# A change to a kernel

A Trainium2 kernel in raw Bass. Each change is traced through the code before it is run; then its result is given, and at the end why.

## The inputs

From the reference program:

~~~python
kernel_name = 'mk_sandwich_d1_jaxref_r8_e8cfbd'
_drawn_inputs = setup_inputs
def setup_inputs(seed: int=0):
    np.random.seed(seed)
    _w = jnp.asarray
    def _L0_attn_setup():
        import jax, jax.numpy as jnp
        import numpy as np
        NUM_HEADS = 16
        key = jax.random.key(seed)
        ks = jax.random.split(key, 11)
        B, S, D = (4, 128, 128)
        M = 128
        hd = D // NUM_HEADS
        s = 0.02
        return {'x': jax.random.normal(ks[0], (B, S, D), jnp.float32), 'Wq': jax.random.normal(ks[1], (D, D), jnp.float32) * s, 'bq': jax.random.normal(ks[2], (D,), jnp.float32) * s, 'Wk': jax.random.normal(ks[3], (D, D), jnp.float32) * s, 'bk': jax.random.normal(ks[4], (D,), jnp.float32) * s, 'Wv': jax.random.normal(ks[5], (D, D), jnp.float32) * s, 'bv': jax.random.normal(ks[6], (D,), jnp.float32) * s, 'Wo': jax.random.normal(ks[7], (D, D), jnp.float32) * s, 'bo': jax.random.normal(ks[8], (D,), jnp.float32) * s, 'rel_k': jax.random.normal(ks[9], (2 * M + 1, hd), jnp.float32), 'rel_v': jax.random.normal(ks[10], (2 * M + 1, hd), jnp.float32)}
    _L0_attn_in = _L0_attn_setup()
    def _L0_ffn_setup():
        import jax, jax.numpy as jnp
        import numpy as np
        E = 16
        H = 128
        F = 256
        TOP_K = 1
        B, S = (2, 128)
        key = jax.random.key(seed)
        ks = jax.random.split(key, 7)
        s = 0.02
        return {'hidden_states': jax.random.normal(ks[0], (B, S, H), jnp.float32), 'w_router': jax.random.normal(ks[1], (E, H), jnp.float32) * s, 'gate_up_proj': jax.random.normal(ks[2], (E, H, 2 * F), jnp.float32) * s, 'down_proj': jax.random.normal(ks[3], (E, F, H), jnp.float32) * s, 'w_gate': jax.random.normal(ks[4], (F, H), jnp.float32) * s, 'w_up': jax.random.normal(ks[5], (F, H), jnp.float32) * s, 'w_down': jax.random.normal(ks[6], (H, F), jnp.float32) * s}
    _L0_ffn_in = _L0_ffn_setup()
    _d = {'L0_attn_x': _L0_attn_in['x'], 'L0_attn_Wq': _L0_attn_in['Wq'], 'L0_attn_bq': _L0_attn_in['bq'], 'L0_attn_Wk': _L0_attn_in['Wk'], 'L0_attn_bk': _L0_attn_in['bk'], 'L0_attn_Wv': _L0_attn_in['Wv'], 'L0_attn_bv': _L0_attn_in['bv'], 'L0_attn_Wo': _L0_attn_in['Wo'], 'L0_attn_bo': _L0_attn_in['bo'], 'L0_attn_rel_k': _L0_attn_in['rel_k'], 'L0_attn_rel_v': _L0_attn_in['rel_v'], 'L0_ffn_w_router': _L0_ffn_in['w_router'], 'L0_ffn_gate_up_proj': _L0_ffn_in['gate_up_proj'], 'L0_ffn_down_proj': _L0_ffn_in['down_proj'], 'L0_ffn_w_gate': _L0_ffn_in['w_gate'], 'L0_ffn_w_up': _L0_ffn_in['w_up'], 'L0_ffn_w_down': _L0_ffn_in['w_down']}
    _x0 = _d['L0_attn_x']
    _d['L0_attn_x'] = jax.random.normal(jax.random.fold_in(jax.random.key(seed), 1), (16, 512, 128), dtype=_x0.dtype)
    del _x0
    return _d
def setup_inputs(seed=0):
    import zlib
    import numpy as np
    out = dict(_drawn_inputs(seed))
    spreads = {}
    factors = {'L0_attn_bq': 3.688, 'L0_attn_Wk': 4.338, 'L0_attn_bk': 8.0}
    for name, (base, spread) in spreads.items():
        noise = np.random.default_rng([zlib.crc32(name.encode()), seed]).standard_normal(out[name].shape)
        drawn = base * np.exp(spread * noise) if base else spread * noise
        out[name] = jnp.asarray(drawn.astype(out[name].dtype))
    for name, factor in factors.items():
        out[name] = (out[name] * factor).astype(out[name].dtype)
    return out
~~~

## The kernel

This version passes the check below. Parts that the changes do not touch are left out, as marked.

~~~python
# ... lines 1 to 4 stand in the diff
F32 = mybir.dt.float32
F16 = mybir.dt.float16
I32 = mybir.dt.int32
U32 = mybir.dt.uint32
ACT = mybir.ActivationFunctionType
ALU = mybir.AluOpType
AX = mybir.AxisListType
B, S, D = 16, 512, 128
H, HD = 16, 8
M = 128
NP = B // 2
P = 128
NT = S // P
E, F = 16, 256
TOK = B * S
TILES = TOK // P
UNITS = 2 * NP
SORTED = TILES + E
EPS = 1e-5
NU, NS, NB = 4, 4, 8
TERMS = ((0, 0), (0, 1), (1, 0))
ROWS_TERM = 3 * HD
ROWS_HEAD = ROWS_TERM + 2
ROWS_REL = NU * ROWS_TERM
ROWS_CON = 4 * ROWS_HEAD
NE8 = 8
SLOTS = 2 * NT * NT * NS
# ... lines 32 to 38 left out
NEAR_BLOCKS = ((0, 2), (0, 3), (1, 4), (2, 4))
NEAR_OUT = (2 * P, P, 0, 0)
Z_W, Z_0 = 384, 255
def attention(nc, out, x, Wq, bq, Wk, bk, Wv, bv, Wo, bo, rel_k, rel_v, w_router, gate_up, down, w_gate, w_up, w_down):
    ctx = ExitStack()
    outer = ExitStack()
    def dram(name, shape, dt):
        return nc.dram_tensor(name, shape, dt, kind="Internal").ap()
# ... lines 47 to 54 left out
    xs_d = dram("xs_d", [SORTED * P, ROW], F32)
    ysh_d = dram("ysh_d", [SORTED * P, D], F32)
    x2T_d = dram("x2T_d", [UNITS, P, S], F32)
    with outer:
        def osb(name, shape, dt):
            return outer.enter_context(nc.sbuf_tensor(name, shape, dt))
        ident = osb("ident", [P, P], F32)
        sgu = osb("sgu", [P, 2 * F], F32)
        sdn = osb("sdn", [P, 2, D], F32)
        ones = osb("ones", [P, P], F32)
        iota_e = osb("iota_e", [P, E], F32)
        owner = osb("owner", [P, E], F32)
        WE = osb("WE", [P, E, 2 * F + 2 * D], F32)
        c15 = osb("c15", [P, NT], F32)
# ... lines 69 to 76 stand in the diff
    if k == 1:
        return eng.tensor_scalar(root[:].bitcast(I32), half[:].bitcast(I32), 1, None, ALU.logical_shift_right)
    return eng.tensor_scalar(root[:].bitcast(I32), root[:].bitcast(I32), -1.0, float(0x5F3759DF - (1 << 22)), ALU.mult, ALU.add)
def newton_step(eng, k, root, half, tmp, c15):
    if k % 4 == 0:
        return eng.tensor_tensor(tmp[:], root[:], root[:], ALU.mult)
    if k % 4 == 1:
        return eng.tensor_tensor(tmp[:], tmp[:], half[:], ALU.mult)
    if k % 4 == 2:
        return eng.tensor_tensor(tmp[:], c15[:], tmp[:], ALU.subtract)
    return eng.tensor_tensor(root[:], root[:], tmp[:], ALU.mult)
def attention_phase(nc, ctx, a):
    (x, Wq, bq, Wk, bk, Wv, bv, Wo, bo, rel_k, rel_v, w_router, w_gate, w_up, w_down) = (
        a[n] for n in "x Wq bq Wk bk Wv bv Wo bo rel_k rel_v w_router w_gate w_up w_down".split())
# ... lines 91 to 103 stand in the diff
    kb = sb("kb", [P, 3])
    vb = sb("vb", [P, 3, P])
    bo_s = sb("bo_s", [P, P])
# ... lines 107 to 118 stand in the diff
    we32 = WE[:].rearrange("p e n -> p (e n)")
    we16 = we32.bitcast(F16)
    n16 = NE8 * H * 32
    Qb = [we16[:, n16 * r:n16 * (r + 1)].rearrange("p (e h q) -> p e h q", e=NE8, h=H) for r in range(2)]
# ... lines 123 to 151 left out
    var2 = sb("var2", [P, NT])
    rstd2 = sb("rstd2", [P, NT])
    rtmp2 = sb("rtmp2", [P, NT])
# ... lines 155 to 182 left out
    unit_act = [w_flat[r][:, 4 * S:6 * S].rearrange("p (c n) -> p c n", c=2) for r in range(2)]
    unit_h = [w_flat[1][:, 2 * S * r:2 * S * (r + 1)].rearrange("p (c n) -> p c n", c=2) for r in range(2)]
    unit_y = [w_flat[r % 2][:, S * (6 + r // 2):S * (7 + r // 2)].rearrange("p (t d) -> p t d", t=NT) for r in range(4)]
    sc = [pb(f"sc{r}", [P, S]) for r in range(2)]
# ... lines 187 to 192 stand in the diff
             "qc_ld0 qc_ld1 kc_ld0 kc_ld1 kc_ld2 kc_ld3 s_done exp_done pv_done pv_ev rel_ev o_st "
             "o_ld o_step O_rdy op_ps ln_step x1_done xn2_done x2T_ps x2T_ev lg_ps lg_read lg_ev "
             "dve_passed pool_passed sp_passed root root2 top_step sg_done number_step sg_step xs_done oh_rdy cnt_ps cnt_read al_step spot_rdy z_st "
             "x2T_st unit_ld0 unit_ld1 unit_ld2 unit_ld3 unit_gu unit_silu unit_hid unit_dn unit_out unit_st0 unit_st1 unit_st2 unit_st3")
    s = {n: sem(n) for n in names.split()}
# ... lines 198 to 202 left out
    unit_st = [s[f"unit_st{r}"] for r in range(4)]
    def at_least(eng, name, value):
        if not (isinstance(value, int) and value <= 0):
            eng.wait_ge(s[name] if isinstance(name, str) else name, value)
# ... lines 207 to 212 left out
        for half in range(2):
            if slot - 64 * half in PREPARE_PE:
                shared.append(("prepare", half, PREPARE_PE[slot - 64 * half]))
        for half in range(2):
# ... lines 217 to 267 left out
    block = ctx.enter_context(nc.Block(no_gpsimd_drain=True))
    @block.sync
    def _(sp):
# ... lines 271 to 532 left out
        for u in range(4, 11):
            load_unit(u)
        store_x2T(NP - 1, 1)
# ... lines 536 to 541 stand in the diff
            k = in_.shape[0]
            return nc.tensor.transpose(out_, in_, ident[0:k, 0:k])
        def prep(n, b2, step, mix):
            c = 2 * n + b2
            if step == 0:
                pe.wait_ge(s["xn_done"], c + 1)
                for t in range(NT):
                    mm = transpose(mix[:, P * t:P * t + P], xn[:, t, :])
                mm.then_inc(s["xT_ps"], 1)
# ... lines 551 to 555 left out
            else:
                for t in range(NT):
                    mm = nc.tensor.matmul(mix[:, P * t:P * t + P], xnT[:, P * t:P * t + P], wvT[:], start=True, stop=True)
                mm.then_inc(s["v_ps"], 1)
# ... lines 560 to 564 left out
        for n in range(4):
            mm = transpose(sc[0][:, P * n:P * n + P], wraw[n])
        for n in range(4):
            mm = transpose(sc[1][:, P * n:P * n + P], gu_raw[n])
        for n in range(2):
            mm = transpose(mix[1][:, P * n:P * n + P], gu_raw[4 + n])
        mm = transpose(mix[1][:, 2 * P:2 * P + E], wr_raw)
# ... lines 572 to 686 left out
        for step in (1, 2, 3):
# ... lines 688 to 704 left out
        def gates_and_ups(u):
            pe.wait_ge(unit_ld[u % 4], 16 * (u // 4 + 1))
            for c in range(2):
                if u == 0:
                    pe.wait_ge(s["exp_done"], SLOTS * NP)
                    pe.wait_ge(s["pv_ev"], 2 * NT * NP)
                at_least(pe, "unit_hid", 2 * u + c - 1)
                nc.tensor.matmul(sc[c][:], sgu[:, P * c:P * c + P], unit_x[u % 4], start=True, stop=True)
                nc.tensor.matmul(pv[c][:], sgu[:, F + P * c:F + P * c + P], unit_x[u % 4], start=True, stop=True).then_inc(s["unit_gu"], 1)
        def downs(u):
            pe.wait_ge(s["unit_hid"], 2 * u + 2)
            if u == 0:
                pe.wait_ge(s["rel_ev"], 2 * NT * NP)
            at_least(pe, "unit_out", u - 1)
            for t in range(NT):
                for c in range(2):
                    mm = nc.tensor.matmul(rel[u % 2][:, P * t:P * t + P], unit_h[u % 2][:, c, P * t:P * t + P], sdn[:, c, :],
                                          start=(c == 0), stop=(c == 1), skip_group_check=True)
            mm.then_inc(s["unit_dn"], 1)
# ... lines 724 to 728 left out
        pe.wait_ge(s["cnt_read"], 2 * NP - 1)
# ... lines 730 to 733 left out
        finish(NP - 1, 1, 1, mix[0])
        downs(6)
        finish(NP - 1, 1, 2, mix[0])
# ... lines 737 to 746 stand in the diff
            c = 2 * n + b2
            if step == 0:
                act.wait_ge(s["xT_ps"], c + 1)
                at_least(act, "v_ps", c)
                nc.scalar.copy(xnT[:], mix[:]).then_inc(s["xnT_rdy"], 1)
# ... lines 752 to 772 left out
        for dst, src in ((wqT, sc[0][:, 0:P]), (wkT, sc[0][:, P:2 * P]), (wvT, sc[0][:, 2 * P:3 * P]), (woT, sc[0][:, 3 * P:4 * P]),
                         (sgu, sc[1][:]), (sdn, mix[1][:, 0:2 * P]), (wrT, mix[1][:, 2 * P:2 * P + E])):
# ... lines 775 to 792 left out
                at_least(act, "pv_done", SLOTS * i + 8 * (tile - 1))
# ... lines 794 to 799 left out
        def finish(n, b2, step, mix):
            c = 2 * n + b2
            if step == 0:
                act.wait_ge(s["x2T_ps"], c + 1)
                at_least(act, "lg_ps", c)
                at_least(act, "x2T_st", 16 * c)
                nc.scalar.copy(x2T[:], mix[:]).then_inc(s["x2T_ev"], 1)
            else:
                act.wait_ge(s["lg_ev"], c + 1)
                nc.scalar.activation(sg[:], lmax[:], ACT.Exp, scale=-1.0).then_inc(s["sg_done"], 1)
# ... lines 810 to 834 left out
        for step in range(1, 7):
            prep(0, 0, step, mix[0])
        by_head(0, 0, 0, range(H))
        for step in range(2):
            prep(0, 1, step, pv[0])
        by_head(0, 0, 1, range(H))
        for step in range(2, 7):
            prep(0, 1, step, pv[0])
        for half in range(2):
            by_head(0, 1, half, range(H))
        for step in range(7):
# ... lines 846 to 850 left out
        def silu(u):
            for c in range(2):
                act.wait_ge(s["unit_gu"], 2 * u + c + 1)
                at_least(act, "unit_hid", 2 * u + c - 3)
                nc.scalar.activation(unit_act[u % 2][:, c, :], sc[c][:], ACT.Silu).then_inc(s["unit_silu"], 1)
        def copy_y(u):
            act.wait_ge(s["unit_dn"], u + 1)
            at_least(act, unit_st[u % 4], 16 * NT * (u // 4))
            nc.scalar.copy(unit_y[u % 4].rearrange("p t d -> p (t d)"), rel[u % 2][:]).then_inc(s["unit_out"], 1)
# ... lines 860 to 866 left out
        finish(NP - 1, 1, 1, mix[0])
        copy_y(7)
        silu(8)
# ... lines 870 to 876 stand in the diff
        def link(ins):
            count[0] += 1
            ins.then_inc(s["dve_set"], 1)
            dve.wait_ge(s["dve_set"], count[0])
# ... lines 881 to 885 left out
        def moments(src, stats, mean_var, half, rs, base, step, part):
            if part == 0:
                for t in range(NT):
                    ins = nc.vector.bn_stats(stats[:, t, :], src[:, t, :])
                ins.then_inc(s[step], 1)
                return
            dve.wait_ge(s[step], base + 1)
            dve.sem_inc(s["dve_passed"], 1)
            for t in range(NT):
                ins = nc.vector.bn_aggr(mean_var[:, t, :], stats[:, t, :])
            ins.then_inc(s[step], 1)
# ... lines 897 to 899 left out
        def normalize(dst, src, mean_var, rs, root, roots):
            dve.wait_ge(s[root], NEWTON_STEPS * (roots + 1))
            for t in range(NT):
                ins = nc.vector.tensor_scalar(dst[:, t, :], src[:, t, :], mean_var[:, t, 0:1], rs[:, t:t + 1], ALU.subtract, ALU.mult)
            return ins
        def prep(n, b2, step, mix=None):
# ... lines 906 to 922 left out
        for step in range(3):
# ... lines 924 to 1057 left out
            def link(k, ins):
                ins.then_inc(s["al_step"], 1)
# ... lines 1060 to 1067 left out
                vec.tensor_copy(counted[:].rearrange("p a t e -> p (a t e)"), mix[:, 0:2 * NT * E]).then_inc(s["cnt_read"], 1)
# ... lines 1069 to 1152 left out
        for step in range(2):
# ... lines 1154 to 1165 left out
        for half in range(2):
            outputs(NP - 1, NT - 1, half)
        def hidden(u):
            for c in range(2):
                dve.wait_ge(s["unit_silu"], 2 * u + c + 1)
                at_least(dve, "unit_dn", u - 1)
                nc.vector.tensor_tensor(unit_h[u % 2][:, c, :], unit_act[u % 2][:, c, :], pv[c][:], ALU.mult).then_inc(s["unit_hid"], 1)
        last = NP - 1
        hidden_at = {14: 0, PLACE_STEPS: 1}
        for since, part in place_at[0]:
            if since >= SLOTS - FINISH[0]:
                place_tokens(last, 0, part, bank("finish", 0, 3))
                if part in hidden_at:
                    hidden(hidden_at[part])
        for u, steps in ((3, range(0, 6)), (4, range(6, 9)), (5, range(9, 13)), (7, range(13, 16))):
            for earlier in range({3: 2, 4: 4, 5: 5, 7: 6}[u], u + 1):
# ... lines 1182 to 1194 stand in the diff
        pool.memset(ident[:], 0.0).then_inc(ps_, 1)
        pool.memset(ones[:], 1.0).then_inc(ps_, 1)
        pool.wait_ge(ps_, 2)
        pool.affine_select(out=ident[:], in_=ident[:], compare_op=ALU.not_equal, fill=1.0, base=0,
                           pattern=[[-1, P]], channel_multiplier=1).then_inc(ps_, 1)
        pool.affine_select(out=tri, in_=ones[:], compare_op=ALU.is_gt, fill=0.0, base=0,
                           pattern=[[1, P]], channel_multiplier=-1).then_inc(ps_, 1)
        pool.tensor_copy(ones16[:], ones[:]).then_inc(ps_, 1)
        pool.affine_select(out=hmask[:], in_=ones[:, 0:H], compare_op=ALU.is_ge, fill=0.0, base=0,
                           pattern=[[-HD, H]], channel_multiplier=1).then_inc(ps_, 1)
        pool.wait_ge(ps_, 6)
        pool.tensor_copy(tri16[:], tri).then_inc(ps_, 1)
        pool.iota(tau_i[:], [[0, 1]], base=0, channel_multiplier=P).then_inc(ps_, 1)
        pool.affine_select(out=hmask[:], in_=hmask[:], compare_op=ALU.is_ge, fill=0.0, base=HD - 1,
                           pattern=[[HD, H]], channel_multiplier=-1).then_inc(ps_, 1)
        pool.iota(number_i[:], [[S, 2], [P, NT // 2]], base=1, channel_multiplier=1).then_inc(ps_, 1)
# ... lines 1211 to 1251 left out
        def split(n, b2):
            split_high(n, b2)
            split_rest(n, b2)
        def refine(root, ve, tmp, name, n):
            for k in range(NEWTON_STEPS):
                newton_step(pool, k, root, ve, tmp, c15).then_inc(s[name], 1)
                pool.wait_ge(s[name], NEWTON_STEPS * n + k + 1)
# ... lines 1259 to 1262 left out
        def root2(n, half, k):
            c = 2 * n + half
            pool.wait_ge(s["ln_step"], 12 * c + 6 * (k + 1))
            refine(rstd2, var2, rtmp2, "root2", 2 * c + k)
# ... lines 1267 to 1293 left out
        def zeros(buf, value=0.0):
            flat = buf[:].rearrange({5: "p a b c d -> p (a b c d)", 4: "p a b c -> p (a b c)", 3: "p a b -> p (a b)", 2: "p a -> p a"}[len(buf.shape)])
# ... lines 1296 to 1305 left out
        for n in range(3):
            pool.partition_all_reduce(bmax[:, n:n + 1], bnd[:, n:n + 1], P, bass.bass_isa.ReduceOp.max).then_inc(ps_, 1)
        pool.memset(vst[:, :, :, :, HD:HD + 1].rearrange("p a b c o -> p (a b) (c o)"), 1.0).then_inc(z, 1)
        for e in range(E):
            pool.memset(iota_e[:, e:e + 1], float(e - E)).then_inc(z, 1)
# ... lines 1311 to 1319 left out
        def scatter_unit(u):
            pool.wait_ge(s["unit_out"], u + 1)
            pool.wait_ge(s["z_st"], 2 * ZERO_STORES)
# ... lines 1323 to 1341 stand in the diff
BOUNDS_MAX = 13
SCALED = BOUNDS + 7
RPART_READY = SCALED + 7
# ... lines 1345 to 1347 left out
NEWTON_STEPS = 12
PLACE_STEPS = 27
# ... lines 1350 to 1363 left out
BY_HEAD = (1, 10, 6, 14)
OUTPUTS_AT = (5, 8)
FINISH = (85, 24)
# ... lines 1367 to 1639 stand in the diff
_OUTS = [((16, 512, 128), "float32")]
def kernel(**inputs):
    import numpy as _np
# ... lines 1643 to 1652 left out
    for i, (shape, dtype) in enumerate(_OUTS):
# ... lines 1654 to 1659 left out
~~~

## The check

Each version is built for the chip and then run in the instruction-level simulator with its race detector on. The run must end, and the outputs must be finite and agree with the reference within bounds. A version can fail by a data race, a semaphore race, a deadlock, NaN or inf, wrong values, a read of memory that it has not written, or a refusal by the build. The simulator fills memory that was never written with NaN and refuses most reads of bytes that still belong to an earlier tile. The race detector takes semaphore waits and drains, with what follows from them, as order. Queue order serves between TensorE's matmuls and transposes, except in the row-tile case below; on another engine it does not order a compute instruction's write after an earlier compute instruction's read, whatever the distance. It also counts as data races, when nothing orders them, two engines on one PSUM bank and 32-partition quadrant, reads included; two matmuls from different row tiles of one tiling mode into one bank and quadrant; and two Pool instructions in which different Q7 cores both read or both write the same 16 partitions, the cores being counted from each operand's start partition. A wait on an engine's compute instruction covers its earlier compute instructions. Most reads of SBUF or PSUM bytes last written under another tensor's name are refused, padding included.

## Change 1, to the kernel above

~~~diff
--- before.py
+++ after.py
@@ -1,4 +1,5 @@
 from contextlib import ExitStack
+import math
 import concourse.bass as bass
 import numpy as np
 from concourse import mybir
@@ -69,8 +70,6 @@
         moe_sem = {n: outer.enter_context(nc.semaphore(n)) for n in MOE_SEMS.split()}
         with ctx:
             attention_phase(nc, ctx, locals())
-        with ExitStack() as moe_ctx:
-            expert_phase(nc, moe_ctx, locals())
 def root_guess_step(eng, k, mean_var, half, root):
     if k == 0:
         return eng.tensor_scalar(half[:], mean_var[:, :, 1], EPS, 0.5, ALU.add, ALU.mult)
@@ -91,13 +90,19 @@
     (qt_d, qm_d, qn_d, kt_d, vs_d, rvp_d, opv_d, orl_d, xs_d, ysh_d, x2T_d) = (
         a[n] for n in "qt_d qm_d qn_d kt_d vs_d rvp_d opv_d orl_d xs_d ysh_d x2T_d".split())
     ident, sgu, sdn, ones, iota_e, owner, WE, c15 = (a[n] for n in "ident sgu sdn ones iota_e owner WE c15".split())
-    gate_up, down, we_ld, scat = a["gate_up"], a["down"], a["moe_sem"]["we_ld"], a["moe_sem"]["scat"]
+    gate_up, down, out, we_ld, scat = a["gate_up"], a["down"], a["out"], a["moe_sem"]["we_ld"], a["moe_sem"]["scat"]
     def sb(name, shape, dt=F32):
         return ctx.enter_context(nc.sbuf_tensor(name, shape, dt))
     def pb(name, shape, dt=F32):
         return ctx.enter_context(nc.psum_tensor(name, shape, dt))
     def sem(name):
         return ctx.enter_context(nc.semaphore(name))
+    def part_of_shared(start, *shape):
+        n = math.prod(shape)
+        assert start + n <= shared_part.shape[1]
+        names = "abc"[:len(shape)]
+        flat = shared_part[:, start:start + n]
+        return flat if len(shape) == 1 else flat.rearrange(f"p ({' '.join(names)}) -> p {' '.join(names)}", **dict(zip(names[1:], shape[1:])))
     wqT, wkT, wvT, woT = (sb(n, [P, P]) for n in ("wqT", "wkT", "wvT", "woT"))
     wrT = sb("wrT", [P, E])
     bq_s = sb("bq_s", [P, 1])
@@ -107,12 +112,14 @@
     escale = sb("escale", [P, 1])
     Wt = sb("Wt", [ROWS_REL, WT_W + 1], F16)
     Wn = sb("Wn", [P, WN_W + 1], F16)
-    Rv = sb("Rv", [P, Z_W, HD])
     hmask = sb("hmask", [P, H])
-    KC = [sb(f"KC{j}", [ROWS_CON, 2, 4, 2, P], F16) for j in range(NT)]
-    VC = [sb(f"VC{j}", [P, 2, 2, H, 9]) for j in range(NT)]
-    QC = [sb(f"QC{r}", [ROWS_CON, 2, 4, 4, P], F16) for r in range(2)]
-    QT = [sb(f"QT{r}", [ROWS_REL, 2, H, P], F16) for r in range(2)]
+    shared_part = sb("shared_part", [P, 4 * 1024 + 2 * 2048 + 2 * 2048 + 4 * 576 + Z_W * HD])
+    part16 = shared_part[:].bitcast(F16)
+    KC = [part16[0:ROWS_CON, 2048 * j:2048 * j + 2048].rearrange("p (b g v k) -> p b g v k", b=2, g=4, v=2) for j in range(NT)]
+    QC = [part16[0:ROWS_CON, 8192 + 4096 * r:12288 + 4096 * r].rearrange("p (b g h q) -> p b g h q", b=2, g=4, h=4) for r in range(2)]
+    QT = [part16[0:ROWS_REL, 16384 + 4096 * r:20480 + 4096 * r].rearrange("p (b h q) -> p b h q", b=2, h=H) for r in range(2)]
+    VC = [shared_part[:, 12288 + 576 * j:12864 + 576 * j].rearrange("p (b v h n) -> p b v h n", b=2, v=2, h=H) for j in range(NT)]
+    Rv = shared_part[:, 14592:14592 + Z_W * HD].rearrange("p (z d) -> p z d", d=HD)
     w = [sb(f"w{r}", [P, NU, 2, H, 32]) for r in range(2)]
     pv_s = sb("pv_s", [P, 2, 4, P])
     rel_s = sb("rel_s", [P, NU, 2 * H, NB])
@@ -187,6 +194,32 @@
     mix = [pb(f"mix{r}", [P, S]) for r in range(2)]
     pv = [pb(f"pv{r}", [P, S]) for r in range(2)]
     rel = [pb(f"rel{r}", [P, S]) for r in range(2)]
+    we = [part_of_shared(768 * r, 2 * F + 2 * D) for r in range(RING)]
+    srow = [part_of_shared(5376 + 1024 * r, GROUP, D) for r in range(2)]
+    x1g = [part_of_shared(7424 + 1032 * r, GROUP, D + 1) for r in range(2)]
+    ysh = [part_of_shared(9488 + 1024 * r, GROUP, D) for r in range(2)]
+    yg = [part_of_shared(11536 + 1024 * r, GROUP, D) for r in range(2)]
+    og = [part_of_shared(13584 + 1024 * r, GROUP, D) for r in range(2)]
+    hT = [part_of_shared(15632 + 256 * r, 2, P) for r in range(4)]
+    act_s = [part_of_shared(16656 + 256 * r, 2, P) for r in range(2)]
+    sT = [part_of_shared(17168 + 128 * r, P) for r in range(2)]
+    eid_p = sb("eid_p", [P, 1])
+    eid_e = sb("eid_e", [P, E])
+    diag = sb("diag", [P, P])
+    eid = sb("eid", [1, SORTED], I32)
+    pad_i = sb("pad_i", [P, GROUP], I32)
+    pad = sb("pad", [P, GROUP])
+    st3 = [sb(f"st3{r}", [P, GROUP, 6]) for r in range(2)]
+    mv3 = [sb(f"mv3{r}", [P, GROUP, 2]) for r in range(2)]
+    var3, rstd3 = ([sb(f"{n}{r}", [P, GROUP]) for r in range(2)] for n in ("var3_", "rstd3_"))
+    rtmp3 = sb("rtmp3", [P, GROUP])
+    oidx_f = [sb(f"oidx_f{r}", [P, GROUP]) for r in range(2)]
+    oidx = [sb(f"oidx{r}", [P, GROUP], U32) for r in range(2)]
+    gu = [sc[r][:].rearrange("p (c n) -> p c n", c=4) for r in range(2)]
+    tr = [mix[r][:, 0:P] for r in range(2)]
+    y_p = [pv[0][:, 0:D], pv[1][:, 0:D], rel[0][:, 0:D], rel[1][:, 0:D]]
+    m = a["moe_sem"]
+    xs_ld, x1_ld, ysh_ld, out_st = ([m[f"{n}{r}"] for r in range(2)] for n in ("xs_ld", "x1_ld", "ysh_ld", "out_st"))
     names = ("w_ld w_ld2 tab pool_set dve_set act_set pe_set sp_set wt_ld rv_ld zeroed kc_zeroed "
              "x_ld0 x_ld1 xn_step xn_done xT_ps xnT_rdy q_ps q_ev k_ps k_read k_ev v_ps v_ev qsplit ksplit "
              "qs_st qn_st qm_step qm_rdy qm_st ks_st vs_st qb_done qn_ld0 qn_ld1 nat_ps mx_done ms_step ms_done ms_st "
@@ -536,6 +569,34 @@
         for u in range(11, UNITS):
             load_unit(u)
         sp.wait_ge(s["z_st"], 2 * ZERO_STORES)
+        def expert_rows(src, g, c0, c1):
+            return src[P * GROUP * g:P * GROUP * (g + 1), c0:c1].rearrange("(k p) n -> p k n", p=P)
+        def load_rows(g):
+            at_least(sp, m["sT_ps"], GROUP * (g - 1))
+            sp.dma_start(srow[g % 2], expert_rows(xs_d, g, 0, D)).then_inc(xs_ld[g % 2], 16)
+        def load_ysh(g):
+            at_least(sp, m["y_ev"], GROUP * (g - 1))
+            sp.dma_start(ysh[g % 2], expert_rows(ysh_d, g, 0, D)).then_inc(ysh_ld[g % 2], 16)
+        def load_x1(g):
+            at_least(sp, m["out_rdy"], 2 * (g - 1))
+            sp.dma_start(x1g[g % 2], expert_rows(xs_d, g, D, ROW)).then_inc(x1_ld[g % 2], 16)
+        sp.wait_ge(s["s_done"], SLOTS * NP)
+        sp.wait_ge(s["pv_done"], SLOTS * NP)
+        sp.wait_ge(scat, 64 * 2 * NP)
+        for g in range(2):
+            load_rows(g)
+        for r in range(4):
+            sp.wait_ge(unit_st[r], 16 * NT * (UNITS // 4))
+        for g in range(2):
+            load_ysh(g)
+        for g in range(2):
+            load_x1(g)
+        for g in range(2, GROUPS):
+            load_rows(g)
+            load_ysh(g)
+            if g > 2:
+                load_x1(g - 1)
+        load_x1(GROUPS - 1)
     @block.tensor
     def _(pe):
         def transpose(out_, in_):
@@ -737,10 +798,49 @@
         downs(7)
         finish(NP - 1, 1, 3, mix[0])
         gates_and_ups(8)
-        for u in range(9, UNITS):
+        for u in range(9, UNITS - 1):
             gates_and_ups(u)
             downs(u - 1)
+        pe.wait_ge(s["cnt_read"], 2 * NP)
+        pe.wait_ge(m["cnt_step"], 3)
+        nc.tensor.matmul(mix[1][:, 0:P], ones[:], diag[:], start=True, stop=True).then_inc(m["cnt_ps2"], 1)
+        gates_and_ups(UNITS - 1)
+        downs(UNITS - 2)
         downs(UNITS - 1)
+        def transpose_rows(n):
+            g, k = n // GROUP, n % GROUP
+            if k == 0:
+                pe.wait_ge(xs_ld[g % 2], 16 * (g // 2 + 1))
+            if n == 0:
+                pe.wait_ge(m["eid_rdy"], 1)
+            at_least(pe, m["sT_ev"], n - 1)
+            nc.tensor.transpose(tr[n % 2], srow[g % 2][:, k, :], ident[:]).then_inc(m["sT_ps"], 1)
+        def expert_gates(n):
+            pe.wait_ge(m["sT_ev"], n + 1)
+            pe.wait_ge(m["we_done"], n + 1)
+            if n == 0:
+                pe.wait_ge(s["unit_hid"], 2 * UNITS)
+            at_least(pe, m["h_done"], n - 1)
+            for c in range(4):
+                mm = nc.tensor.matmul(gu[n % 2][:, c, :], we[n % RING][:, P * c:P * c + P], sT[n % 2], start=True, stop=True)
+            mm.then_inc(m["gu_ps"], 1)
+        def expert_downs(n):
+            pe.wait_ge(m["h_done"], n + 1)
+            if n == 2:
+                pe.wait_ge(s["unit_out"], UNITS)
+            at_least(pe, m["y_ev"], n - 3)
+            for c in range(2):
+                mm = nc.tensor.matmul(y_p[n % 4], hT[n % 4][:, c, :], we[n % RING][:, 2 * F + D * c:2 * F + D * c + D], start=(c == 0), stop=(c == 1))
+            mm.then_inc(m["y_ps"], 1)
+        transpose_rows(0)
+        for n in range(SORTED):
+            if n < SORTED - 1:
+                transpose_rows(n + 1)
+            expert_gates(n)
+            if n >= 2:
+                expert_downs(n - 2)
+        for n in (SORTED - 2, SORTED - 1):
+            expert_downs(n)
     @block.scalar
     def _(act):
         def prep(n, b2, step, mix):
@@ -870,7 +970,30 @@
         for u in range(9, UNITS):
             silu(u)
             copy_y(u - 1)
+        def expert_weights(n):
+            at_least(act, m["y_ps"], n - RING + 1)
+            e = act.value_load(eid[0:1, n:n + 1], min_val=0, max_val=E - 1)
+            nc.scalar.copy(we[n % RING], WE[:, bass.ds(e, 1), :].rearrange("p o n -> p (o n)")).then_inc(m["we_done"], 1)
+        def copy_rows(n):
+            act.wait_ge(m["sT_ps"], n + 1)
+            at_least(act, m["gu_ps"], n - 1)
+            nc.scalar.copy(sT[n % 2], tr[n % 2]).then_inc(m["sT_ev"], 1)
+        def expert_silu(n):
+            act.wait_ge(m["gu_ps"], n + 1)
+            at_least(act, m["h_done"], n - 1)
+            nc.scalar.activation(act_s[n % 2], gu[n % 2][:, 0:2, :], ACT.Silu).then_inc(m["silu_done"], 1)
+        act.wait_ge(m["we_ld"], 48)
+        act.wait_ge(m["eid_rdy"], 1)
+        for n in range(AHEAD):
+            expert_weights(n)
         copy_y(UNITS - 1)
+        copy_rows(0)
+        for n in range(SORTED):
+            if n < SORTED - 1:
+                copy_rows(n + 1)
+            expert_silu(n)
+            if n + AHEAD < SORTED:
+                expert_weights(n + AHEAD)
     @block.vector
     def _(dve):
         count = [0]
@@ -1182,13 +1305,125 @@
                 hidden(earlier)
             for step in steps:
                 finish(last, 1, step, mix[0])
+            if u in (4, 5):
+                base = NEWTON_STEPS * (2 * (2 * last + 1) + u - 4)
+                dve.wait_ge(s["ln_step"], 12 * (2 * last + 1) + 6 * (u - 3))
+                for k in range(NEWTON_STEPS):
+                    dve.wait_ge(s["root2"], base + k)
+                    newton_step(nc.vector, k, rstd2, var2, rtmp2, c15).then_inc(s["root2"], 1)
         place_tokens(last, 1, 0, mix[0])
         finish(last, 1, 16, mix[0])
+        def expert_ids():
+            dve.wait_ge(s["al_step"], PLACE_STEPS * (2 * NP))
+            nc.vector.scalar_tensor_tensor(out=eid_e[:], in0=iota_e[:], scalar=float(E), in1=owner[:], op0=ALU.add, op1=ALU.mult).then_inc(m["cnt_step"], 1)
+            dve.wait_ge(m["cnt_step"], 1)
+            nc.vector.tensor_reduce(eid_p[:], eid_e[:], AX.X, ALU.add).then_inc(m["cnt_step"], 1)
+            dve.wait_ge(m["cnt_step"], 2)
+            nc.vector.tensor_scalar(diag[:], ident[:], eid_p[:, 0:1], None, ALU.mult).then_inc(m["cnt_step"], 1)
+            dve.wait_ge(m["iotas"], 1)
+            nc.vector.tensor_copy(pad[:], pad_i[:]).then_inc(m["cnt_step"], 1)
+        def expert_ids_read():
+            dve.wait_ge(m["cnt_step"], 4)
+            dve.wait_ge(m["cnt_ps2"], 1)
+            nc.vector.tensor_copy(eid[:], mix[1][0:1, 0:SORTED]).then_inc(m["eid_rdy"], 1)
         for u in range(8, UNITS):
             hidden(u)
             for part in range(1, PLACE_STEPS + 1):
                 if (part - 1) // 9 == u - 8:
                     place_tokens(last, 1, part, None)
+            if u == 11:
+                expert_ids()
+            if u == 14:
+                expert_ids_read()
+        def expert_hidden(n):
+            dve.wait_ge(m["silu_done"], n + 1)
+            at_least(dve, m["y_ps"], n - 3)
+            nc.vector.tensor_tensor(hT[n % 4], act_s[n % 2], gu[n % 2][:, 2:4, :], ALU.mult).then_inc(m["h_done"], 1)
+        def add_shared(n):
+            g, k = n // GROUP, n % GROUP
+            if k == 0:
+                dve.wait_ge(ysh_ld[g % 2], 16 * (g // 2 + 1))
+                at_least(dve, m["fin_step"], 4 * (g - 2) + 1)
+            dve.wait_ge(m["y_ps"], n + 1)
+            nc.vector.tensor_tensor(yg[g % 2][:, k, :], y_p[n % 4], ysh[g % 2][:, k, :], ALU.add).then_inc(m["y_ev"], 1)
+        def expert_moments(n):
+            g, k = n // GROUP, n % GROUP
+            dve.wait_ge(m["y_ev"], n + 1)
+            nc.vector.bn_stats(st3[g % 2][:, k, :], yg[g % 2][:, k, :]).then_inc(m["st_step"], 1)
+        def mean_and_variance(n):
+            g, k = n // GROUP, n % GROUP
+            dve.wait_ge(m["st_step"], n + 1)
+            nc.vector.bn_aggr(mv3[g % 2][:, k, :], st3[g % 2][:, k, :]).then_inc(m["mv_step"], 1)
+        def refine(f, k):
+            g, k0, size = ENDINGS[f]
+            tiles = slice(k0, k0 + size)
+            half, root, tmp = var3[g % 2][:, tiles], rstd3[g % 2][:, tiles], rtmp3[:, tiles]
+            if k == 0:
+                dve.wait_ge(m["mv_step"], GROUP * g + k0 + size)
+                ins = nc.vector.tensor_scalar(half, mv3[g % 2][:, tiles, 1], EPS, 0.5, ALU.add, ALU.mult)
+            else:
+                dve.wait_ge(m["root3"], REFINE_STEPS * f + k)
+                if k == 1:
+                    ins = nc.vector.tensor_scalar(root.bitcast(I32), half.bitcast(I32), 1, None, ALU.logical_shift_right)
+                elif k == 2:
+                    ins = nc.vector.tensor_scalar(root.bitcast(I32), root.bitcast(I32), -1.0, float(0x5F3759DF - (1 << 22) - (1 << 31)), ALU.mult, ALU.add)
+                elif k % 3 == 0:
+                    ins = nc.vector.tensor_tensor(tmp, root, root, ALU.mult)
+                elif k % 3 == 1:
+                    ins = nc.vector.tensor_tensor(tmp, tmp, half, ALU.mult)
+                else:
+                    ins = nc.vector.scalar_tensor_tensor(out=root, in0=tmp, scalar=1.5, in1=root, op0=ALU.subtract, op1=ALU.mult)
+            ins.then_inc(m["root3"], 1)
+        def places(g):
+            num = x1g[g % 2][:, :, D]
+            dve.wait_ge(x1_ld[g % 2], 16 * (g // 2 + 1))
+            at_least(dve, out_st[g % 2], 16 * GROUP * (g // 2))
+            nc.vector.scalar_tensor_tensor(out=oidx_f[g % 2][:], in0=num, scalar=0.0, in1=pad[:], op0=ALU.is_equal, op1=ALU.mult).then_inc(m["oidx_step"], 1)
+            dve.wait_ge(m["oidx_step"], 2 * g + 1)
+            nc.vector.scalar_tensor_tensor(out=oidx_f[g % 2][:], in0=num, scalar=1.0, in1=oidx_f[g % 2][:], op0=ALU.subtract, op1=ALU.max).then_inc(m["oidx_step"], 1)
+            dve.wait_ge(m["oidx_step"], 2 * g + 2)
+            nc.vector.tensor_copy(oidx[g % 2][:], oidx_f[g % 2][:]).then_inc(m["oidx_rdy"], 1)
+        def expert_normalize(f, quarter):
+            g, k0, size = ENDINGS[f]
+            if quarter == 0:
+                dve.wait_ge(m["root3"], REFINE_STEPS * (f + 1))
+                if k0 == 0:
+                    at_least(dve, out_st[g % 2], 16 * GROUP * (g // 2))
+            for k in range(k0 + size // 4 * quarter, k0 + size // 4 * (quarter + 1)):
+                ins = nc.vector.tensor_scalar(og[g % 2][:, k, :], yg[g % 2][:, k, :], mv3[g % 2][:, k, 0:1], rstd3[g % 2][:, k:k + 1], ALU.subtract, ALU.mult)
+            ins.then_inc(m["fin_step"], 1)
+        def residual(f, half):
+            g, k0, size = ENDINGS[f]
+            dve.wait_ge(m["fin_step"], 4 * f + 2 * half + 2)
+            tiles = slice(k0 + size // 2 * half, k0 + size // 2 * (half + 1))
+            nc.vector.tensor_tensor(og[g % 2][:, tiles, :], og[g % 2][:, tiles, :], x1g[g % 2][:, tiles, 0:D], ALU.add).then_inc(m["out_rdy"], 1)
+        def ending(f, step, third):
+            g, k0, size = ENDINGS[f]
+            since = step - (GROUP * g + k0 + size + 5)
+            if 0 <= since < REFINE_STEPS // 3:
+                refine(f, 3 * since + third)
+            since -= REFINE_STEPS // 3
+            if third == 2:
+                if since == -1 and k0 == 0:
+                    places(g)
+                if since == 2:
+                    residual(f, 0)
+                if since == 4:
+                    residual(f, 1)
+                if 0 <= since < 4:
+                    expert_normalize(f, since)
+        for n in range(SORTED + 5 + REFINE_STEPS // 3 + 5):
+            for third in range(3):
+                for f in range(len(ENDINGS)):
+                    ending(f, n, third)
+                if third == 0 and n < SORTED:
+                    expert_hidden(n)
+                if third == 1 and 0 <= n - 3 < SORTED:
+                    add_shared(n - 3)
+            if 0 <= n - 5 < SORTED:
+                mean_and_variance(n - 5)
+            if 0 <= n - 4 < SORTED:
+                expert_moments(n - 4)
     @block.gpsimd
     def _(pool):
         ps_ = s["pool_set"]
@@ -1323,19 +1558,28 @@
             for t in range(NT):
                 pool.indirect_dma_start(ysh_d, bass.IndirectOffsetOnAxis(ap=spots[:, NT * u + t:NT * u + t + 1], axis=0),
                                         unit_y[u % 4][:, t, :], None).then_inc(unit_st[u % 4], 16)
-        for u in range(3):
-            scatter_unit(u)
-        root2(NP - 1, 1, 0)
-        scatter_unit(3)
-        root2(NP - 1, 1, 1)
-        for u in range(4, 11):
+        pool.iota(pad_i[:], [[P, GROUP]], base=NOWHERE, channel_multiplier=1).then_inc(m["iotas"], 1)
+        for u in range(11):
             scatter_unit(u)
         scatter(NP - 1, 1)
         for u in range(11, UNITS):
             scatter_unit(u)
+        def store_rows(f):
+            g, k0, size = ENDINGS[f]
+            if k0 == 0:
+                pool.wait_ge(m["oidx_rdy"], g + 1)
+            for k in range(size):
+                if k % (size // 2) == 0:
+                    pool.wait_ge(m["out_rdy"], 2 * f + 2 * k // size + 1)
+                pool.indirect_dma_start(out.rearrange("b s d -> (b s) d"), bass.IndirectOffsetOnAxis(ap=oidx[g % 2][:, k0 + k:k0 + k + 1], axis=0),
+                                        og[g % 2][:, k0 + k, :], None, bounds_check=TOK - 1, oob_is_err=False).then_inc(out_st[g % 2], 16)
+        for f in range(len(ENDINGS)):
+            store_rows(f)
         pool.wait_ge(scat, 64 * 2 * NP)
         for r in range(4):
             pool.wait_ge(unit_st[r], 16 * NT * (UNITS // 4))
+        for r in range(2):
+            pool.wait_ge(out_st[r], 16 * GROUP * (GROUPS // 2))
 IDENT_READY = 3
 EARLY = 8 + 4
 BOUNDS = EARLY + 8
@@ -1367,273 +1611,15 @@
 LOAD_O = (79, 16)
 MOE_SEMS = ("scat we_ld cnt_ps2 cnt_step eid_rdy iotas xs_ld0 xs_ld1 x1_ld0 x1_ld1 ysh_ld0 ysh_ld1 sT_ps sT_ev we_done gu_ps silu_done "
             "h_done y_ps y_ev st_step mv_step dve_passed2 pool_passed2 fin_step root3 oidx_step oidx_rdy out_rdy out_st0 out_st1")
-RING = 8
+RING = 7
 GROUP = 8
 GROUPS = SORTED // GROUP
 ROW = 2 * D + 1
 HALF = D
 NOWHERE = 1 << 20
-def expert_phase(nc, ctx, a):
-    s = a["moe_sem"]
-    xs_d, ysh_d, out = a["xs_d"], a["ysh_d"], a["out"]
-    ident, ones, iota_e, owner, WE, c15 = (a[n] for n in "ident ones iota_e owner WE c15".split())
-    def sb(name, shape, dt=F32):
-        return ctx.enter_context(nc.sbuf_tensor(name, shape, dt))
-    def pb(name, shape, dt=F32):
-        return ctx.enter_context(nc.psum_tensor(name, shape, dt))
-    eid_p = sb("eid_p", [P, 1])
-    eid_e = sb("eid_e", [P, E])
-    diag = sb("diag", [P, P])
-    eid = sb("eid", [1, SORTED], I32)
-    pad_i = sb("pad_i", [P, GROUP], I32)
-    pad = sb("pad", [P, GROUP])
-    srow = [sb(f"srow{r}", [P, GROUP, D]) for r in range(2)]
-    x1g = [sb(f"x1g{r}", [P, GROUP, D + 1]) for r in range(2)]
-    ysh = [sb(f"ysh{r}", [P, GROUP, D]) for r in range(2)]
-    sT = [sb(f"sT{r}", [P, P]) for r in range(2)]
-    we = [sb(f"we{r}", [P, 2 * F + 2 * D]) for r in range(RING)]
-    act_s = [sb(f"act_s{r}", [P, 2, P]) for r in range(2)]
-    hT = [sb(f"hT{r}", [P, 2, P]) for r in range(4)]
-    yg = [sb(f"yg{r}", [P, GROUP, D]) for r in range(2)]
-    st3 = [sb(f"st3{r}", [P, GROUP, 6]) for r in range(2)]
-    mv3 = [sb(f"mv3{r}", [P, GROUP, 2]) for r in range(2)]
-    var3, rstd3 = ([sb(f"{n}{r}", [P, GROUP]) for r in range(2)] for n in ("var3_", "rstd3_"))
-    rtmp3 = sb("rtmp3", [P, GROUP])
-    c15g = sb("c15g", [P, GROUP])
-    og = [sb(f"og{r}", [P, GROUP, D]) for r in range(2)]
-    oidx_f = [sb(f"oidx_f{r}", [P, GROUP]) for r in range(2)]
-    oidx = [sb(f"oidx{r}", [P, GROUP], U32) for r in range(2)]
-    gu = [pb(f"gu{r}", [P, 4, P]) for r in range(2)]
-    tr = [pb(f"tr{r}", [P, P]) for r in range(2)]
-    y_p = [pb(f"y_p{r}", [P, D]) for r in range(4)]
-    def ring(name, n):
-        return [s[f"{name}{r}"] for r in range(n)]
-    xs_ld, x1_ld, ysh_ld, out_st = ring("xs_ld", 2), ring("x1_ld", 2), ring("ysh_ld", 2), ring("out_st", 2)
-    def at_least(eng, semaphore, value):
-        if not (isinstance(value, int) and value <= 0):
-            eng.wait_ge(semaphore, value)
-    def loop(eng, body):
-        for i in range(GROUPS // 2):
-            body(i, i == 0, i == GROUPS // 2 - 1)
-    def times(g, r, per_group):
-        return per_group * (g // 2) if isinstance(g, int) else per_group // 2 * (g - r)
-    block = ctx.enter_context(nc.Block(no_gpsimd_drain=True))
-    @block.sync
-    def _(sp):
-        def rows(src, g, c0, c1):
-            return src[bass.ds(g * GROUP * P, GROUP * P), c0:c1].rearrange("(k p) n -> p k n", p=P)
-        def load_rows(g, r):
-            at_least(sp, s["sT_ps"], GROUP * (g - 1))
-            sp.dma_start(srow[r][:], rows(xs_d, g, 0, D)).then_inc(xs_ld[r], 16)
-        def load_ysh(g, r):
-            at_least(sp, s["y_ev"], GROUP * (g - 1))
-            sp.dma_start(ysh[r][:], rows(ysh_d, g, 0, D)).then_inc(ysh_ld[r], 16)
-        def load_x1(g, r):
-            at_least(sp, s["out_rdy"], 2 * (g - 1))
-            sp.dma_start(x1g[r][:], rows(xs_d, g, D, ROW)).then_inc(x1_ld[r], 16)
-        load_rows(0, 0)
-        load_ysh(0, 0)
-        def groups(i, first, last):
-            for r in range(2):
-                if not (last and r == 1):
-                    load_rows(2 * i + r + 1, 1 - r)
-                load_x1(2 * i + r, r)
-                if not (last and r == 1):
-                    load_ysh(2 * i + r + 1, 1 - r)
-        loop(sp, groups)
-    @block.gpsimd
-    def _(pool):
-        pool.iota(pad_i[:], [[P, GROUP]], base=NOWHERE, channel_multiplier=1).then_inc(s["iotas"], 1)
-        pool.memset(c15g[:], 1.5).then_inc(s["iotas"], 1)
-        def store(g, r):
-            pool.wait_ge(s["oidx_rdy"], g + 1)
-            pool.sem_inc(s["pool_passed2"], 1)
-            for k in range(GROUP):
-                if k % (GROUP // 2) == 0:
-                    pool.wait_ge(s["out_rdy"], 2 * g + 2 * k // GROUP + 1)
-                    pool.sem_inc(s["pool_passed2"], 1)
-                pool.indirect_dma_start(out.rearrange("b s d -> (b s) d"), bass.IndirectOffsetOnAxis(ap=oidx[r][:, k:k + 1], axis=0),
-                                        og[r][:, k, :], None, bounds_check=TOK - 1, oob_is_err=False).then_inc(out_st[r], 16)
-        def groups(i, first, last):
-            for r in range(2):
-                store(2 * i + r, r)
-        loop(pool, groups)
-        for r in range(2):
-            pool.wait_ge(out_st[r], 16 * GROUP * (GROUPS // 2))
-    @block.tensor
-    def _(pe):
-        pe.wait_ge(s["cnt_step"], 3)
-        nc.tensor.matmul(gu[0][:, 0, :], ones[:], diag[:], start=True, stop=True).then_inc(s["cnt_ps2"], 1)
-        pe.wait_ge(s["eid_rdy"], 1)
-        def transpose_rows(n, m, i):
-            k, r = m % GROUP, m // GROUP
-            if k == 0:
-                pe.wait_ge(xs_ld[r], 16 * (i + 1))
-            at_least(pe, s["sT_ev"], n - 1)
-            nc.tensor.transpose(tr[k % 2][:], srow[r][:, k, :], ident[:]).then_inc(s["sT_ps"], 1)
-        def gates_and_ups(n, m):
-            pe.wait_ge(s["sT_ev"], n + 1)
-            pe.wait_ge(s["we_done"], n + 1)
-            at_least(pe, s["h_done"], n - 1)
-            for c in range(4):
-                mm = nc.tensor.matmul(gu[m % 2][:, c, :], we[m % RING][:, P * c:P * c + P], sT[m % 2][:], start=True, stop=True)
-            mm.then_inc(s["gu_ps"], 1)
-        def downs(n, m):
-            pe.wait_ge(s["h_done"], n + 1)
-            at_least(pe, s["y_ev"], n - 3)
-            for c in range(2):
-                mm = nc.tensor.matmul(y_p[m % 4][:], hT[m % 4][:, c, :], we[m % RING][:, 2 * F + D * c:2 * F + D * c + D], start=(c == 0), stop=(c == 1))
-            mm.then_inc(s["y_ps"], 1)
-        transpose_rows(0, 0, 0)
-        def groups(i, first, last):
-            for m in range(2 * GROUP):
-                n = 2 * GROUP * i + m
-                if m < 2 * GROUP - 1:
-                    transpose_rows(n + 1, m + 1, i)
-                elif not last:
-                    transpose_rows(n + 1, 0, i + 1)
-                gates_and_ups(n, m)
-                if not (first and m < 2):
-                    downs(n - 2, m - 2)
-        loop(pe, groups)
-        for n in (SORTED - 2, SORTED - 1):
-            downs(n, n)
-    @block.scalar
-    def _(act):
-        act.wait_ge(s["we_ld"], 48)
-        act.wait_ge(s["eid_rdy"], 1)
-        def weights(n, m):
-            at_least(act, s["y_ps"], n - RING + 1)
-            e = act.value_load(eid[0:1, bass.ds(n, 1)], min_val=0, max_val=E - 1)
-            nc.scalar.copy(we[m % RING][:], WE[:, bass.ds(e, 1), :].rearrange("p o n -> p (o n)")).then_inc(s["we_done"], 1)
-        def copy_rows(n, m):
-            act.wait_ge(s["sT_ps"], n + 1)
-            at_least(act, s["gu_ps"], n - 1)
-            nc.scalar.copy(sT[m % 2][:], tr[m % 2][:]).then_inc(s["sT_ev"], 1)
-        def silu(n, m):
-            act.wait_ge(s["gu_ps"], n + 1)
-            at_least(act, s["h_done"], n - 1)
-            nc.scalar.activation(act_s[m % 2][:], gu[m % 2][:, 0:2, :], ACT.Silu).then_inc(s["silu_done"], 1)
-        for n in range(AHEAD):
-            weights(n, n)
-        copy_rows(0, 0)
-        def groups(i, first, last):
-            for m in range(2 * GROUP):
-                n = 2 * GROUP * i + m
-                if not (last and m == 2 * GROUP - 1):
-                    copy_rows(n + 1, m + 1)
-                silu(n, m)
-                if not (last and m + AHEAD >= 2 * GROUP):
-                    weights(n + AHEAD, m + AHEAD)
-        loop(act, groups)
-    @block.vector
-    def _(dve):
-        count = [0]
-        def link(ins):
-            count[0] += 1
-            ins.then_inc(s["cnt_step"], 1)
-            dve.wait_ge(s["cnt_step"], count[0])
-        link(nc.vector.scalar_tensor_tensor(out=eid_e[:], in0=iota_e[:], scalar=float(E), in1=owner[:], op0=ALU.add, op1=ALU.mult))
-        link(nc.vector.tensor_reduce(eid_p[:], eid_e[:], AX.X, ALU.add))
-        link(nc.vector.tensor_scalar(diag[:], ident[:], eid_p[:, 0:1], None, ALU.mult))
-        dve.wait_ge(s["iotas"], 2)
-        link(nc.vector.tensor_copy(pad[:], pad_i[:]))
-        dve.wait_ge(s["cnt_ps2"], 1)
-        nc.vector.tensor_copy(eid[:], gu[0][0:1, 0, 0:SORTED]).then_inc(s["eid_rdy"], 1)
-        def hidden(n, m):
-            dve.wait_ge(s["silu_done"], n + 1)
-            at_least(dve, s["y_ps"], n - 3)
-            nc.vector.tensor_tensor(hT[m % 4][:], act_s[m % 2][:], gu[m % 2][:, 2:4, :], ALU.mult).then_inc(s["h_done"], 1)
-        def add_shared(n, m, i):
-            k, r = m % GROUP, m // GROUP
-            if k == 0:
-                dve.wait_ge(ysh_ld[r], 16 * (i + 1))
-                at_least(dve, s["fin_step"], 4 * (2 * i + r - 2) + 1)
-            dve.wait_ge(s["y_ps"], n + 1)
-            nc.vector.tensor_tensor(yg[r][:, k, :], y_p[m % 4][:], ysh[r][:, k, :], ALU.add).then_inc(s["y_ev"], 1)
-        def moments(n, m):
-            k, r = m % GROUP, m // GROUP
-            dve.wait_ge(s["y_ev"], n + 1)
-            nc.vector.bn_stats(st3[r][:, k, :], yg[r][:, k, :]).then_inc(s["st_step"], 1)
-        def mean_and_variance(n, m):
-            k, r = m % GROUP, m // GROUP
-            dve.wait_ge(s["st_step"], n + 1)
-            dve.sem_inc(s["dve_passed2"], 1)
-            nc.vector.bn_aggr(mv3[r][:, k, :], st3[r][:, k, :]).then_inc(s["mv_step"], 1)
-        def refine(g, r, k):
-            if k == 0:
-                dve.wait_ge(s["mv_step"], GROUP * (g + 1))
-            else:
-                dve.wait_ge(s["root3"], REFINE_STEPS * g + k)
-            if k < 3:
-                ins = root_guess_step(nc.vector, k, mv3[r], var3[r], rstd3[r])
-            else:
-                ins = newton_step(nc.vector, k - 3, rstd3[r], var3[r], rtmp3, c15g)
-            ins.then_inc(s["root3"], 1)
-        def places(g, r):
-            num = x1g[r][:, :, D]
-            dve.wait_ge(x1_ld[r], times(g, r, 16) + 16)
-            at_least(dve, out_st[r], times(g, r, 16 * GROUP))
-            nc.vector.scalar_tensor_tensor(out=oidx_f[r][:], in0=num, scalar=0.0, in1=pad[:], op0=ALU.is_equal, op1=ALU.mult).then_inc(s["oidx_step"], 1)
-            dve.wait_ge(s["oidx_step"], 2 * g + 1)
-            nc.vector.scalar_tensor_tensor(out=oidx_f[r][:], in0=num, scalar=1.0, in1=oidx_f[r][:], op0=ALU.subtract, op1=ALU.max).then_inc(s["oidx_step"], 1)
-            dve.wait_ge(s["oidx_step"], 2 * g + 2)
-            nc.vector.tensor_copy(oidx[r][:], oidx_f[r][:]).then_inc(s["oidx_rdy"], 1)
-        def normalize(g, r, quarter):
-            if quarter == 0:
-                dve.wait_ge(s["root3"], REFINE_STEPS * (g + 1))
-                at_least(dve, out_st[r], times(g, r, 16 * GROUP))
-            for k in range(GROUP // 4 * quarter, GROUP // 4 * (quarter + 1)):
-                ins = nc.vector.tensor_scalar(og[r][:, k, :], yg[r][:, k, :], mv3[r][:, k, 0:1], rstd3[r][:, k:k + 1], ALU.subtract, ALU.mult)
-            ins.then_inc(s["fin_step"], 1)
-        def residual(g, r, half):
-            dve.wait_ge(s["fin_step"], 4 * g + 2 * half + 2)
-            tiles = slice(GROUP // 2 * half, GROUP // 2 * (half + 1))
-            nc.vector.tensor_tensor(og[r][:, tiles, :], og[r][:, tiles, :], x1g[r][:, tiles, 0:D], ALU.add).then_inc(s["out_rdy"], 1)
-        def finish(since, g, r):
-            if since == REFINED - 1:
-                places(g, r)
-            if since == REFINED + 2:
-                residual(g, r, 0)
-            if since == REFINED + 4:
-                residual(g, r, 1)
-            if REFINED <= since < REFINED + 4:
-                normalize(g, r, since - REFINED)
-        def refine_now(since, g, r, third):
-            if GROUP + 5 <= since < REFINED:
-                refine(g, r, 3 * (since - GROUP - 5) + third)
-        def groups(i, first, last):
-            for m in range(2 * GROUP):
-                n = 2 * GROUP * i + m
-                live = [(m % GROUP + GROUP * ago, 2 * i + m // GROUP - ago, (m // GROUP - ago) % 2) for ago in (0, 1, 2)
-                        if not (first and m // GROUP < ago)]
-                for since, g, r in live:
-                    refine_now(since, g, r, 0)
-                hidden(n, m)
-                for since, g, r in live:
-                    refine_now(since, g, r, 1)
-                if not (first and m < 3):
-                    add_shared(n - 3, (m - 3) % (2 * GROUP), i if m >= 3 else i - 1)
-                for since, g, r in live:
-                    refine_now(since, g, r, 2)
-                    finish(since, g, r)
-                if not (first and m < 5):
-                    mean_and_variance(n - 5, (m - 5) % (2 * GROUP))
-                if not (first and m < 4):
-                    moments(n - 4, (m - 4) % (2 * GROUP))
-        loop(dve, groups)
-        for step in range(2 * GROUP, 4 * GROUP):
-            for q in range(2):
-                since, g = step - GROUP * q, GROUPS - 2 + q
-                for third in range(3):
-                    refine_now(since, g, q, third)
-                finish(since, g, q)
-            for ago, do in ((3, lambda n, m: add_shared(n, m, GROUPS // 2 - 1)), (5, mean_and_variance), (4, moments)):
-                if step - ago < 2 * GROUP:
-                    do(SORTED - 2 * GROUP + step - ago, step - ago)
 AHEAD = 4
-REFINE_STEPS = 3 + NEWTON_STEPS
-REFINED = GROUP + 5 + REFINE_STEPS // 3
+REFINE_STEPS = 3 + 9
+ENDINGS = [(g, 0, GROUP) for g in range(GROUPS - 1)] + [(GROUPS - 1, 0, GROUP // 2), (GROUPS - 1, GROUP // 2, GROUP // 2)]
 _INS = ["L0_attn_x", "L0_attn_Wq", "L0_attn_bq", "L0_attn_Wk", "L0_attn_bk", "L0_attn_Wv", "L0_attn_bv", "L0_attn_Wo", "L0_attn_bo",
         "L0_attn_rel_k", "L0_attn_rel_v", "L0_ffn_w_router", "L0_ffn_gate_up_proj", "L0_ffn_down_proj",
         "L0_ffn_w_gate", "L0_ffn_w_up", "L0_ffn_w_down"]
~~~

### Trace

1. Hunks in order.
 - `import math`.
 - `expert_phase` and its block are removed.
 - `part_of_shared` is added.
 - KC, QC, QT, VC, Rv become views of `shared_part`.
 - Expert buffers become views of it too, and expert PSUM becomes sc, mix, pv, rel.
 - SP gets the group loads; PE gets an id matmul just before `gates_and_ups(UNITS - 1)`, and the expert loop; ACT gets weight copies, row copies and silu.
 - DVE gets the last two Newton runs, the ids and the expert tail. Pool loses `root2(NP - 1, 1, *)` and gains `iota` and `store_rows`.
 - RING goes 8 to 7, REFINE_STEPS 15 to 12, and ENDINGS splits group 9.

2. Layout in 4-byte words. KC takes 4*1024 (0..4096), QC 4096..8192, QT 8192..12288, VC 4*576 to 14592, Rv 3072 to 17664, which equals the declared size. The f16 offsets 8192 and 16384 are words 4096 and 8192. The second life: we 7*768=5376, srow to 7424, x1g to 9488, ysh 11536, yg 13584, og 15632, hT 16656, act_s 17168, sT 17424. Nothing overlaps within it. All bytes carry one tensor name, so the other-name refusal does not arise. The small new tensors are about 2 KiB per partition; the total cannot be formed.

3. Who still reads the old contents at each first overwrite?
 - SP's DMAs land in words 5376..11536 (QC, QT) after `sp.wait_ge(s["s_done"], SLOTS * NP)` and `pv_done`, which cover earlier PE reads.
 - ACT's `we` writes follow `eid_rdy`, reached through DVE's wait on `cnt_ps2`, a PE instruction after all attention matmuls.
 - sT follows `sT_ps`, act_s `gu_ps`, hT `silu_done`, yg `y_ps`. og comes later still.
 - Could unit buffers lie in this region? `unit_act`, `unit_h`, `unit_y` are w_flat slices. The lines for `unit_x` are left out; w_flat[0][:, 0:4*S] is the unclaimed room and would hold four of them.

4. Newton on DVE, with last=7 and c=15. u=4: base=12*30, `ln_step` wait 180+6. u=5: base=12*31, wait 180+12. Both match the old `root2` numbers. Does an earlier finish step need the root before DVE computes it? Steps 6..8 run in u=4, 9..12 in u=5, 13 in u=7. The printed `moments` has part 0 with a return, then a part that does bn_aggr and falls on into lines 897 to 899, which fit a loop over the three guess steps. So a root may take add, part 0, part 1 (6, 7, 8), then normalize, residual, part 0, part 1 (9 to 12), with the second normalize at 13. That fits the two places exactly. The body of `finish` is left out, so a hang here is not excluded, only unlikely.

5. The `root2` semaphore now has two incrementers. DVE's first wait is for 360, which needs every Pool increment; its own follow only after that. No wait can be met by a different mix. `rtmp2` and `rstd2` are covered by the same waits.

6. Ids. Parts 1 to 27 run nine per unit at u=8,9,10; `expert_ids` runs at u=11 and waits `al_step` 27*16=432. The count per part is left out, though the name and loop agree. `iotas` comes from Pool before `scatter_unit(0)`. PE at u=14 does gates 14 and downs 13, then waits `cnt_step` 3 (set at u=11), then matmuls into mix[1]. DVE reads it after hidden(14). gates(15) needs unit_hid 29 and 30, issued before that read, so no cycle. ACT waits for eid_rdy after silu(15), and copy_y(15) follows; hidden(15) needs only silu(15). Closed.

7. PSUM. transpose 0 and 1 write mix[0], mix[1] after `eid_rdy`, behind DVE's last mix reads. sc is reused after `unit_hid` 32, which implies silu. pv[0], pv[1] have the same wait; rel[0], rel[1] wait at n=2 on `unit_out` 16. In steady state gu waits h_done n-1, tr waits sT_ev n-1, y_p waits y_ev n-3; silu and hidden on one bank are ordered by `silu_done`.

8. Ring 7: weights(n) waits y_ps n-6, meaning downs(n-7) is done. ACT issues weights(n+4) after silu(n), needing downs(n-3), which PE issued in iteration n-1. No cycle.

9. SP order. g=2 loads rows (sT_ps 8) and ysh (y_ev 8). g=3 loads rows, ysh (16), then x1 of 2 (out_rdy 2, residual 0 at DVE step 21); places(2) is at step 32. Generally x1(g-1) waits for a residual at step 8g-3, before rows(g+1) are wanted at 8g+8. Last: x1(9) waits out_rdy 16, f=7. DRAM reads follow `scat` 1024, all unit_st counts and z_st.

10. DVE hazards on reuse. add_shared(8g) at step 8g+3 waits fin_step 4(g-2)+1; k=2 at 8g+5 comes after residual(f,0) at 8g+3, which waited 4f+2; k=4 at 8g+7 follows residual(f,1) at 8g+5. mv3: bn_aggr(8g) waits bn_stats(8g), issued after quarter 3 at step 8g+4. Refinements run f=8 at steps 77..80, f=9 at 81..84, f=10 at 85..88, so root3 counts 12*f+k stay in sequence and rtmp3 is ordered by them.

11. Split group 9: size 4 gives one tile per quarter, two per half. Pool waits 2f+1 at k=0 and 2f+2 at k=2. `places(9)` runs once, for k0==0. out_st ends at 16*8*5=640 per ring. All match.

12. Does the changed root give the right sign? The seed constant minus 2^31 sets the sign bit, so root starts negative; about -5.5e8 minus 5e8 stays within int32. `(tmp-1.5)*root` flips the sign each time: +, -, + after three. Three iterations from a 3% seed reach fp32 accuracy. Values hold.

13. Forecast: no fault found. The riskiest new accesses are the writes over the attention operands, closed by `sp.wait_ge(s["s_done"], SLOTS * NP)` and `act.wait_ge(m["eid_rdy"], 1)`. The main doubt is the unseen finish steps around the moved Newton run, where a mismatch would hang; SBUF space is a smaller one. A pass is expected.

Verdict before the run: it passes the check (chance of passing: 82 in 100).

### Result

The version passed the check. It also gave the right result on a Trainium2 chip.

## Why change 1 passed

A near version deadlocked:

~~~text
DeadlockException: Deadlock detected!
simulate(): machine quiescent with 22 timeline(s) still parked — deadlock:
  Core 0: PE waits for DVE, DVE waits for PE.
  Core 0: PE is stuck at I-24175 (Matmult, kernel.py:773): unit_hid (Sem220) is 24 and must be >= 25. DVE I-36118 (TensorTensor, kernel.py:1295) would add 1, but comes 2 instructions after I-36115, where DVE is stuck; 7 more instructions would add to it.
  Core 0: DVE is stuck at I-36115 (TensorCopy, kernel.py:1327): cnt_ps2 (Sem102) is 0 and must be >= 1. PE I-24209 (Matmult, kernel.py:806) would add 1, but comes 28 instructions after I-24175, where PE is stuck.
[cut]
~~~

From that version to this one:

~~~diff
--- before.py
+++ after.py
@@ -1323,4 +1323,5 @@
             dve.wait_ge(m["iotas"], 1)
             nc.vector.tensor_copy(pad[:], pad_i[:]).then_inc(m["cnt_step"], 1)
+        def expert_ids_read():
             dve.wait_ge(m["cnt_step"], 4)
             dve.wait_ge(m["cnt_ps2"], 1)
@@ -1333,4 +1334,6 @@
             if u == 11:
                 expert_ids()
+            if u == 14:
+                expert_ids_read()
         def expert_hidden(n):
             dve.wait_ge(m["silu_done"], n + 1)
~~~

The place where the near version broke was the expert-id round trip between PE and DVE. Three facts from the code decide it:

- PE's `cnt_ps2` matmul stands behind `gates_and_ups(14)` and `downs(13)`, which need `unit_hid` 28 at most.
- `hidden(u)` adds 2 to `unit_hid`, and DVE issues in order.
- DVE must therefore have issued `hidden(13)` before it waits on `cnt_ps2`; gates 14 pass on that 28.

Here `if u == 14:` calls `expert_ids_read()` after `hidden(14)`, when the `unit_hid` increments issued total 30. The three `cnt_step` increments PE needs come at u=11. `hidden(15)`, issued after the read, is not needed by the id matmul.

In the near version the `cnt_ps2` wait and the copy to `eid` sat inside `expert_ids`, at u=11. The message shows this: DVE is stuck at the TensorCopy with `cnt_ps2` 0. `unit_hid` is 24, which is `hidden(0)` to `hidden(11)`. PE is stuck at >= 25, which is `2 * u + c - 1` for u=13, c=0. The id matmul stands 28 instructions later on PE. Each engine waits for the other. The added `def expert_ids_read():` and the `if u == 14:` call remove the cycle. The wait values come from the code, the stuck values from the message.

The trace in hindsight. Step 6 decided it: it traced the id matmul behind gates 14 and downs 13, and the read behind `hidden(14)`.

One slip there: "hidden(15) needs only silu(15)". It also waits `at_least(dve, "unit_dn", u - 1)`, so 14, given by `downs(13)`, which PE issues before the id matmul. The absence of a cycle still holds.

Step 9 is too wide in saying that the DRAM reads follow all `unit_st` counts: `load_rows(0)` and `load_rows(1)` are issued before those waits. They read only `xs_d`, which the `unit_st` scatters do not write, so its conclusion holds.

Step 4 rested on left-out `finish` lines, and step 3 guessed the place of `unit_x`. The pass settles, in the build and the simulator, the doubts about a hang in the moved Newton run and about SBUF space; the chip run separately gave the right result.

To carry over. When a cross-engine round trip is placed inside a pipelined loop, compute the counts the producer needs before its reply. Check that the waiting engine has issued those increments before the wait, and not at a later trip.
